# A change to a kernel

A Trainium2 kernel in raw Bass. Each change is traced through the code before it is run; then its result is given, and at the end why.

## The inputs

From the reference program:

~~~python
kernel_name = 'mk_decoder_postln_d1_seqx_r4_0fdf3f'
~~~

The reference program's inputs, by name, type and shape:

~~~text
x: float32 [8, 512, 256]
ctx_512: float32 [8, 1024, 128]
L0_attn_W_qkv: float32 [256, 3072]
L0_attn_RF: float32 [16, 64, 64]
L0_attn_W_out: float32 [1024, 256]
L0_attn_b_out: float32 [256]
L0_xattn_Wk: float32 [256, 256]
L0_xattn_bk: float32 [256]
L0_xattn_Wq: float32 [256, 256]
L0_xattn_bq: float32 [256]
L0_xattn_Wv: float32 [256, 256]
L0_xattn_bv: float32 [256]
L0_xattn_Wck: float32 [128, 256]
L0_xattn_bck: float32 [256]
L0_xattn_Wcq: float32 [256, 256]
L0_xattn_bcq: float32 [256]
L0_xattn_Wcv: float32 [128, 256]
L0_xattn_bcv: float32 [256]
L0_xattn_Wp: float32 [256, 256]
L0_xattn_bp: float32 [256]
L0_ffn_gate_w: float32 [8, 256]
L0_ffn_gate_b: float32 [8]
L0_ffn_w1: float32 [8, 1024, 256]
L0_ffn_b1: float32 [8, 1024]
L0_ffn_w2: float32 [8, 256, 1024]
L0_ffn_b2: float32 [8, 256]
~~~

## The kernel

This version passes the check below. Parts that the changes do not touch are left out, as marked.

~~~python
import numpy as np
import concourse.bass as bass
from concourse import mybir
from contextlib import ExitStack
F32 = mybir.dt.float32
F32R = mybir.dt.float32r
BF16 = mybir.dt.bfloat16
I32 = mybir.dt.int32
U32 = mybir.dt.uint32
ALU = mybir.AluOpType
ACT = mybir.ActivationFunctionType
AX = mybir.AxisListType
P = 128
B, T, C = 8, 512, 256
NT = T // P
KC = C // P
LH, LD = 16, 64
LR = LH * LD
NPAIR = LH // 2
QUAD = 32
NQ = P // QUAD
XH, XD = 16, 16
TC_, CC = 1024, 128
NTC = TC_ // P
# ... lines 25 to 28 left out
SCALE = float(1.0 / np.sqrt(XD))
NEG = -1e30
LOWEST = -3.0e38
HROW = 4 * XD
MROW = HROW // NT
ZW = 32
HG = 2
HP = P // HG
VW = XD + 1
RW = XD + 1
# ... lines 39 to 51 left out
JN = {name: n for n, (name, _, _, _) in enumerate(JOBS)}
WHO = {name: who for name, who, _, _ in JOBS}
SLOT = {name: slot for name, _, slot, _ in JOBS}
FORMER = {name: former for name, _, _, former in JOBS}
HALF = {"x1a": 0, "x1b": 1, "qc1": 0, "q1": 1, "proj0": 0, "proj1": 1}
ACT_AT = {name: sum(who in "AB" for _, who, _, _ in JOBS[:n + 1]) for name, n in JN.items()}
DVE_AT = {name: sum(who in "DB" for _, who, _, _ in JOBS[:n + 1]) for name, n in JN.items()}
# ... lines 59 to 64 left out
HB = 2
PAIRS = XH // HB
SLOTS = 5
EARLY = 2
SLOT_LOADS = [sum(p % SLOTS == i for p in range(PAIRS)) for i in range(SLOTS)]
BANK = 512
MAX_SELF = [[(3, 0)], [(2, 0), (0, 384)], [(1, 0)]]
EXP_SELF = [[(0, 0)], [(1, 0), (3, 384)], [(2, 0)]]
NSELF = len(EXP_SELF)
NU = NSELF + NTC
E_COLS = [512, 512, 256] + [BANK] * NTC
NMU = 2 * NT + len(MAX_SELF)
MBANKS = 3
MAXES = NMU * HB
ERING = 4
# ... lines 80 to 85 stand in the diff
    return slice(half * LD, (half + 1) * LD)
FIRST_PARTS = [("k1", 0), ("qf0", 0), ("qf0", 1), ("qf1", 0), ("qf1", 1)]
PARTS = {"qf0": 2, "qf1": 2, "qf2": 2, "qf3": 2, "kf2": 2}
def heads_order():
    maxima = []
    for p in range(PAIRS):
        maxima += [("max", p, m) for m in range(MAXES)]
    for p in range(PAIRS):
        at = maxima.index(("max", p, MAXES - 1)) + 1 + (ROW_AFTER if p + 1 < PAIRS else 0)
        maxima.insert(at, ("row", p, 0))
    def take(count):
        taken = []
        while maxima and (count or maxima[0][0] == "row"):
# ... lines 99 to 101 left out
    order = []
    for name, part in FIRST_PARTS:
        order += take(3)
        order.append(("part", name, part))
    order += take(MAXES + AHEAD - 3 * len(FIRST_PARTS))
    turns, late = [], []
    steps = PAIRS * NU
    for k in range(0, steps + BEHIND, 2):
        order += take(HB)
        weighed = late + [m for m in (k - BEHIND, k - BEHIND + 1) if m >= 0]
        late = []
        if turns:
            order.append(turns.pop())
        for m in weighed:
            if m % NU == 0 and m and order[-1] == ("keep", m // NU - 1, 0):
                late.append(m)
                continue
            order.append(("weigh", *divmod(m, NU)))
            if m % NU == NU - 1:
                order.append(("keep", m // NU, 0))
                turns.append(("turn", m // NU, 0))
        order += take(HB)
        order += [("exp", *divmod(m, NU)) for m in (k, k + 1) if m < steps]
        order += [("weigh", *divmod(m, NU)) for m in late]
        late = []
# ... lines 127 to 136 stand in the diff
NTILE = (B * T + E * (TILE - 1)) // TILE
assert NTILE % 2 == 1
MORE = T // TILE
CR = C + 1
E_STEPS = 30
NOBODY = float(1 << 20)
BLANKS = 3
GROUP = 512 // TILE
assert NTILE * TILE >= B * T + E * (TILE - 1) - (TILE - 1)
def decoder(nc, x, xT, ctxT, wqkT, wv_l, rf, w_out, b_out, wk, bk, wq, bq, wv, bv, wck, bck, wcq, bcq,
            wcv, bcv, wp, bp, gate_wT, gate_b, w1T, b1p, w2T, b2, ident_d, mask_qk, mask_kq, sel_d, fold_d,
            tri_d, iota_d, number_d, out, nb=B):
    xs = nc.dram_tensor("xs", [NTILE, TILE, CR], F32, kind="Internal").ap()
    ctx = ExitStack()
    with ctx:
# ... lines 152 to 161 left out
        attentions(nc, x, xT, ctxT, wqkT, wv_l, rf, w_out, b_out, wk, bk, wq, bq, wv, bv, wck, bck,
                   wcq, bcq, wcv, bcv, wp, bp, gate_wT, gate_b, w2T, ident_d, mask_qk, mask_kq, sel_d, fold_d,
                   tri_d, iota_d, number_d, ident, eid, w2s, w1s, b1s, w1T, b1p, s_moved, s_w2, s_w, xs, nb)
        experts(nc, ident, eid, w2s, w1s, b1s, s_moved, s_w2, s_w, xs, w1T, b1p, b2, out)
def attentions(nc, x, xT, ctxT, wqkT, wv_l, rf, w_out, b_out, wk, bk, wq, bq, wv, bv, wck, bck,
               wcq, bcq, wcv, bcv, wp, bp, gate_wT, gate_b, w2T, ident_d, mask_qk, mask_kq, sel_d, fold_d,
               tri_d, iota_d, number_d, ident, eid, w2s, w1s, b1s, w1T, b1p, s_moved, s_w2, s_w, xs, nb):
    scr_k = {name: nc.dram_tensor(f"scr_{name}", [PAIRS, HB, XD, 2, w], F32, kind="Internal").ap()
             for name, w in (("k", T), ("kc", TC_))}
    scr_q = {name: nc.dram_tensor(f"scr_{name}", [PAIRS, HB, XD, 2, 2, T], F32, kind="Internal").ap()
             for name in ("q", "qc")}
    ctx = ExitStack()
    with ctx:
        def sb(name, shape, dt=F32):
            return ctx.enter_context(nc.sbuf_tensor(name, shape, dt))
        def sem(name):
            return ctx.enter_context(nc.semaphore(name))
        hk = [sb(f"hk{i}", [P, T + TC_], F32R) for i in range(SLOTS - 1)]
        hq = [sb(f"hq{i}", [P, 2 * T], F32R) for i in range(SLOTS - 1)]
# ... lines 181 to 187 stand in the diff
        wv_s = sb("wv_s", [P, KC, C])
        with nc.sbuf_tensor("den", [P, T], F32) as den, nc.sbuf_tensor("rhi", [P, T], F32R) as rhi, \
                nc.sbuf_tensor("rT", [P, T], F32R) as rT:
            pass
        with nc.sbuf_tensor("whole", [P, len(POOL_LOW), T], F32) as whole:
            pass
        hk.append(sb("hk4", [P, T + TC_], F32R))
        with nc.sbuf_tensor("big_c", [P, 4 * LR], F32) as big_c:
            pass
        vca = sb("vca", [P, NTC, XH, VW])
        es = sb("es", [P, ERING, HB * BANK])
# ... lines 199 to 245 left out
        craw = [sb(f"craw{i}", [P, NT, HB, 3]) for i in range(2)]
# ... lines 247 to 250 left out
        rec = sb("rec", [P, 2 * NT * HB])
        yn = sb("yn", [P, 2 * NT * HB, XD])
        y_s = sb("y_s", [P, NT, C])
        psum01 = y_s[:].rearrange("p i c -> p (i c)")
# ... lines 255 to 285 left out
        ps = [ctx.enter_context(nc.psum_tensor(f"ps{i}", [P, 2 * BANK], F32)) for i in range(4)]
        eslot = [ps[2], ps[3]]
        mbank = [ps[0][:, 0:BANK], ps[0][:, BANK:2 * BANK], ps[1][:, 0:BANK]]
# ... lines 289 to 313 left out
        s_ring = sem("s_ring")
        s_red = sem("s_red")
        s_max = sem("s_max")
        s_mrow = sem("s_mrow")
        s_sc = sem("s_sc")
        s_exp = sem("s_exp")
        s_av = sem("s_av")
        s_cut = sem("s_cut")
        s_vone = sem("s_vone")
# ... lines 323 to 328 stand in the diff
        s_blank = sem("s_blank")
# ... lines 330 to 335 stand in the diff
        WJ = NPAIR // 2
        LOADS = 31
        SEL_DMA = 4 * NQ
        xs_flat = xs.rearrange("t r c -> (t r c)").rearrange("(p n) -> p n", p=P)
        blank = x1[:].rearrange("p i c -> p (i c)")[:, 0:BLANKS * CR]
        NZ = NTILE * TILE // (P * BLANKS)
        assert NZ * P * BLANKS == NTILE * TILE
        @block.sync
        def _(sp):
# ... lines 345 to 365 left out
            const(y_s[:, 0, 0:P], tri_d)
# ... lines 367 to 371 left out
            for s in range(2):
                for a in range(2):
                    for a2 in range(2):
                        half = SWAP[s] ^ a2
                        const(wo[half * LD:(half + 1) * LD, 2 * s + a:NPAIR:4, :], wo_v[s, a, a2])
# ... lines 377 to 381 left out
            for n, src in enumerate((bk, bck, bq, bcq)):
                sp.dma_start(bias_c[:, n, :], src.rearrange("(k p) -> p k", p=P),
                             allow_slow_non_contiguous=True).then_inc(s_const, 16)
            for n, src in enumerate((bv, bcv)):
                sp.dma_start(bv_c[:, n, :], src.rearrange("(k p) -> p k", p=P),
                             allow_slow_non_contiguous=True).then_inc(s_const, 16)
            for dst, src in ((bo_bc, b_out), (bp_bc, bp), (gb_bc, gate_b)):
                const(dst[:], src.rearrange("(a c) -> a c", a=1).broadcast_to([P, dst.shape[1]]))
            sp.wait_ge(s_zsel, 1)
            for q in range(NQ):
                for dup in range(2):
                    for half in range(2):
                        row, head = q * QUAD + 4 * dup + 2 * half, 2 * (half * NQ + q)
                        sp.dma_start(sel_f[row:row + 2], sel_d[head:head + 2]).then_inc(s_sel, 16)
# ... lines 396 to 398 left out
            def store(b, name):
# ... lines 400 to 402 left out
                else:
                    sp.wait_ge(s_low, b * len(POOL_LOW) + (POOL_LOW.index(name) + 1))
                half = slice(int(name[-1]) * PAIRS // 2, (int(name[-1]) + 1) * PAIRS // 2)
                if name[:-1] in scr_k:
                    to = scr_k[name[:-1]][half]
                    sp.dma_start(to.rearrange("p a r w t -> (p a r) w t"),
                                 stage[:, stg, :, at:at + to.shape[-1]].bitcast(F32)).then_inc(s_st[name], 16)
                else:
                    to = scr_q[name[:-1]][half]
# ... lines 412 to 418 left out
            def free_slot(b, p):
                if p >= SLOTS:
                    sp.wait_ge(s_sc, cur(b, NEXP, (p - SLOTS + 1) * NU))
# ... lines 422 to 425 left out
            def load_keys(name, p, at, done):
                src = scr_k[name][p].rearrange("a r w t -> (a r w) t")
                rows, cols = src.shape
                sp.dma_start(hk[p % SLOTS][:, at:at + cols].bitcast(F32),
                             src.unsqueeze(1).broadcast_to([rows, 2, cols])).then_inc(done, 16)
# ... lines 431 to 440 left out
            with sp.Fori(0, nb) as b:
                following = sp.snap((b + 1) % nb)
# ... lines 443 to 449 left out
                for p in range(PAIRS // 2):
# ... lines 451 to 464 left out
                for n in ("qc1", "q1", "k1"):
                    store(b, n)
                sp.sem_inc(s_pace, 1)
                for p in range(EARLY, PAIRS):
                    if p == PAIRS // 2:
                        stored(b, ("kc1", "qc1", "q1", "k1"))
                    if p >= PAIRS // 2:
                        free_slot(b, p)
                        load_cross_keys(p)
# ... lines 474 to 479 stand in the diff
            sp.wait_ge(s_dve, N_DVE * (nb + 1))
            sp.wait_ge(s_eid, nb)
            load_weights(sp, eid, w1s, b1s, w1T, b1p, s_w, 0, 0)
            sp.wait_ge(s_x, (nb + 1) * 32)
            sp.wait_ge(s_ctx, (nb + 1) * 16)
            sp.wait_ge(s_blank, 16 * NZ)
        @block.gpsimd
        def _(pool):
            pool.sem_inc(s_xb, 2)
            pool.sem_inc(s_cut, PAIRS * NSELF)
            nc.gpsimd.iota(rowno[:], [[0, 1]], base=0, channel_multiplier=1).then_inc(s_rows, 1)
# ... lines 491 to 494 left out
            def first_sum():
                nc.gpsimd.tensor_tensor(psum01, phik[:, 0, :], phik[:, 1, :], ALU.add).then_inc(s_psum, 1)
# ... lines 497 to 499 left out
            with pool.Fori(0, nb) as b:
                pool.wait_ge(s_x, (b + 1) * 32)
                pool.wait_ge(s_dve, cur(b, N_DVE, DVE_AT["proj1"] - N_DVE))
                for i in range(NT):
                    last = nc.gpsimd.tensor_tensor(xb[:, i, :], x_s[:, i, :], bo_bc[:], ALU.add)
                last.then_inc(s_xb, 1)
                pool.wait_ge(s_tile, cur(b, NJ, JN["attn1"] + 1))
                pool.sem_inc(s_past, 1)
                nc.gpsimd.memset(vca[:, :, :, XD:VW], 1.0).then_inc(s_vone, 1)
                pool.wait_ge(s_ln, cur(b, 2, 1))
                for i in range(NT):
                    last = nc.gpsimd.tensor_tensor(xb[:, i, :], x1[:, i, 0:C], bp_bc[:], ALU.add)
                last.then_inc(s_xb, 1)
                for n, name in enumerate(POOL_LOW):
                    stg, at, _ = STAGED[name]
# ... lines 515 to 530 stand in the diff
                pool.sem_inc(s_past, 1)
                for i in range(NT):
                    nc.gpsimd.indirect_dma_start(
                        xs_rows, bass.IndirectOffsetOnAxis(slot[:, i:i + 1], 0), x1[:, i, :], None,
                        bounds_check=NTILE * TILE - 1).then_inc(s_moved, 16)
                pool.wait_ge(s_moved, (b + 1) * (NT * 16))
                pool.sem_inc(s_sent, 1)
        @block.tensor
        def _(pe):
            mm, tr = nc.tensor.matmul, nc.tensor.transpose
            pe.sem_inc(s_ring, NRING)
            pe.sem_inc(s_sc, NEXP)
            pe.sem_inc(s_av, NEXP)
# ... lines 544 to 568 left out
            def job(b, name, fill, act=None, dve=None, hold=False):
                fill(ready(b, name, act, dve, hold)).then_inc(s_tile, 1)
            def part(b, name, n, fill):
                last = fill(ready(b, name) if n == 0 else ps[SLOT[name]], (n,))
                if n == PARTS[name] - 1:
                    last.then_inc(s_tile, 1)
            def ring_slot(b, entry):
                n = RING_AT[entry]
                if n >= MBANKS:
# ... lines 578 to 583 stand in the diff
            def max_unit(b, p, m):
                n, a = divmod(m, HB)
                i = p % SLOTS
                if (n, a) == (0, 0):
                    pe.wait_ge(s_cross[i], (b * SLOT_LOADS[i] + (p // SLOTS + 1)) * (2 * 16))
                if (n, a) == (2 * NT, 0):
                    pe.wait_ge(s_self[i], (b * SLOT_LOADS[i] + (p // SLOTS + 1)) * (2 * 16))
                pb, at = ring_slot(b, ("max", p, m)), slice(a * HROW, (a + 1) * HROW)
                if n >= 2 * NT:
                    for t, col in MAX_SELF[n - 2 * NT]:
                        w = (t + 1) * P
                        last = mm(pb[:, col:col + w], hq[i][at, t * P:(t + 1) * P], hk[i][at, 0:w], start=True, stop=True)
                else:
                    t, half = divmod(n, 2)
                    last = mm(pb, hq[i][at, T + t * P:T + (t + 1) * P],
                              hk[i][at, T + half * BANK:T + (half + 1) * BANK], start=True, stop=True)
                last.then_inc(s_ring, 1)
            def maxima_rows(b, p):
                pb = ring_slot(b, ("row", p, 0))
                pe.wait_ge(s_max, cur(b, PAIRS, p + 1))
                tr(pb[:, 0:P], mpad[:], ident[:]).then_inc(s_ring, 1)
            def exp_scores(b, p, n):
                i, k = p % SLOTS, p * NU + n
                if n == 0:
                    pe.wait_ge(s_mrow, cur(b, PAIRS, p + 1))
                if k == 0:
                    pe.wait_ge(s_act, cur(b, N_ACT, ACT_AT["qf1"]))
                pe.wait_ge(s_exp, cur(b, NEXP, k - 1))
                pb = [eslot[k % 2][:, a * BANK:(a + 1) * BANK] for a in range(HB)]
                rows = [slice(a * HROW, (a + 1) * HROW) for a in range(HB)]
                w = int(n >= NSELF)
                neg = [minus[at, w:w + 1].broadcast_to([HROW, P]) for at in rows]
                if n < NSELF:
                    for j, col in EXP_SELF[n]:
                        w = T - j * P
                        for a, at in enumerate(rows):
                            mm(pb[a][:, col:col + w], hk[i][at, j * P:(j + 1) * P], hq[i][at, j * P:T],
                               start=True, stop=False)
                        for a, at in enumerate(rows):
                            last = mm(pb[a][:, col:col + w], neg[a], mrow[p % 2][at, j * P:T], start=False, stop=True)
                else:
                    j = n - NSELF
                    for a, at in enumerate(rows):
                        mm(pb[a], hk[i][at, T + j * P:T + (j + 1) * P], hq[i][at, T:2 * T], start=True, stop=False)
                    for a, at in enumerate(rows):
                        last = mm(pb[a], neg[a], mrow[p % 2][at, :], start=False, stop=True)
                last.then_inc(s_sc, 1)
            def weigh(b, p, n):
                if p == 0 and n == 0:
                    pe.wait_ge(s_vone, b + 1)
                if n == 0:
                    pe.wait_ge(s_keep, cur(b, PAIRS, p))
                e, own = es[:, (p * NU + n) % ERING], n < NSELF
                if own:
                    pe.wait_ge(s_cut, cur(b, PAIRS * NSELF, p * NSELF + n + 1))
                else:
                    pe.wait_ge(s_exp, cur(b, NEXP, p * NU + n + 1))
                z = zbank[:, 0:T // 2] if own else zbank[:, T // 2:T]
                for j, col in (EXP_SELF[n] if own else [(n - NSELF, 0)]):
                    first = j if own else 0
                    for f in range(2):
# ... lines 645 to 647 left out
                        for a in range(HB):
                            at = a * BANK + col + (tiles[0] - first) * P
                            weights = e[:, at:at + P] if len(tiles) == 1 else \
                                e[:, a * BANK + col:a * BANK + col + T].rearrange("p (c f t) -> p c f t", c=2, f=2)[:, :, f, :] \
                                if first == 0 else e[:, at:at + 3 * P].rearrange("p (c t) -> p c t", c=3)[:, 0:3:2, :]
                            row = (f * HB + a) * ZW
                            last = mm(z[row:row + VW, (2 - len(tiles)) * P:2 * P], (va if own else vca)[:, j, p * HB + a, :], weights,
                                      start=n in (0, NSELF), stop=n in (NSELF - 1, NU - 1))
                last.then_inc(s_av, 1)
            def turn_results(b, p):
                pb = ring_slot(b, ("turn", p, 0))
                pe.wait_ge(s_keep, cur(b, PAIRS, p + 1))
                for w in range(2):
                    for c in range(2):
                        col = (w * 2 + c) * P
                        last = tr(pb[:, col:col + P], zk[:, w, c * P:(c + 1) * P], ident[:])
                last.then_inc(s_ring, 1)
# ... lines 665 to 673 left out
            def kfeat(i):
                def fill(t, halves=(0, 1)):
                    for half in halves:
                        for c in range(KC):
                            last = mm(t[:, half * 512:(half + 1) * 512], xT_s[:, c, i * P:(i + 1) * P],
                                      wkf[:, c, half * 512:(half + 1) * 512], start=c == 0, stop=c == KC - 1)
# ... lines 680 to 691 left out
            for c in range(KC):
                last = mm(ps[0][:, 0:C], bv_c[:, 0, c:c + 1].broadcast_to([P, P]), wp_s[:, c, :], start=c == 0, stop=c == KC - 1)
# ... lines 694 to 696 left out
            with pe.Fori(0, nb) as b:
                def gprod(m):
                    def fill(t):
                        for i in range(NT):
                            if m == 0 and i == NT - 1:
                                pe.wait_ge(s_act, cur(b, N_ACT, 0))
                            for half in range(2):
                                last = mm(t[:, half * 512:(half + 1) * 512], x_s[:, i, m * P:(m + 1) * P],
                                          phik[:, i, half * 512:(half + 1) * 512], start=i == 0, stop=i == NT - 1)
# ... lines 706 to 731 left out
                def kcprod(m):
                    def fill(t):
                        for half in range(2):
                            last = mm(t[:, half * 512:(half + 1) * 512], wck_s[:, m * P:(m + 1) * P],
                                      ctxT_s[:, half * 512:(half + 1) * 512], start=True, stop=True)
# ... lines 737 to 764 left out
                def attn(half):
                    def fill(t):
                        for k in range(2):
                            if half == 0 and k == 1:
                                pe.wait_ge(s_act, cur(b, N_ACT, ACT_AT["m1"]))
                                pe.wait_ge(s_dve, cur(b, N_DVE, DVE_AT["bc3"]))
                            for a in range(2):
                                i = 2 * half + a
# ... lines 773 to 789 left out
                def turn(src):
# ... lines 791 to 814 left out
                def rows(src, w, tiles=range(NT)):
                    def fill(t):
                        for n, i in enumerate(tiles):
# ... lines 818 to 825 left out
                job(b, "v", rows(x1T, wv_s))
# ... lines 827 to 829 left out
                for kind, p, n in ORDER:
                    if kind == "max":
                        max_unit(b, p, n)
                    elif kind == "row":
                        maxima_rows(b, p)
                    elif kind == "exp":
                        exp_scores(b, p, n)
                    elif kind == "weigh":
                        weigh(b, p, n)
                    elif kind == "turn":
                        turn_results(b, p)
                    elif p == "k1":
                        job(b, p, proj(wk_s, 1))
                    elif p == "qf0" and n == 0:
                        pe.wait_ge(s_x, (b + 2) * 32)
                        part(b, p, n, qfeat(0))
                    elif kind == "part":
                        part(b, p, n, qfeat(int(p[-1])))
                pe.wait_ge(s_ys, cur(b, PAIRS, PAIRS))
                job(b, "yT", turn(y_s))
                part(b, "qf3", 0, qfeat(3))
                job(b, "proj0", rows(yT_s, wp_s, (0, 1)), act="yT")
                job(b, "proj1", rows(yT_s, wp_s, (2, 3)))
# ... lines 853 to 856 left out
                job(b, "x2T", turn(x1))
# ... lines 858 to 866 left out
                def rank(t):
                    mm(t[:, 0:NT * E], tri[:], onehot[:].rearrange("p i e -> p (i e)"), start=True, stop=False)
                    for i in range(NT - 1):
                        mm(t[:, (i + 1) * E:NT * E], ones[:], onehot[:, i].unsqueeze(1).broadcast_to([P, NT - 1 - i, E]),
                           start=False, stop=i == NT - 2)
                    for i in range(NT):
                        last = mm(t[:, NT * E:(NT + 1) * E], ones[:], onehot[:, i], start=i == 0, stop=i == NT - 1)
                    return last
                job(b, "rank", rank, dve="gate")
                job(b, "kf3", kfeat(3))
        @block.scalar
        def _(act):
# ... lines 879 to 884 stand in the diff
                return nc.scalar.activation(phik[:, i, :], t[:], ACT.Relu)
            for n in range(2 * NQF):
                act.wait_ge(s_early, n + 1)
                (relu_q(n, ps[n]) if n < NQF else relu_k(n - NQF, ps[n - NQF])).then_inc(s_relu, 1)
            act.wait_ge(s_relu, 2 * NQF)
            act.sem_inc(s_act, N_ACT)
            with act.Fori(0, nb) as b:
                def full(name):
                    act.wait_ge(s_tile, cur(b, NJ, JN[name] + 1))
# ... lines 894 to 897 left out
                nc.scalar.activation(g_s[:, 0, :], t[:], ACT.Copy).then_inc(s_act, 1)
# ... lines 899 to 908 left out
                nc.scalar.activation(g_s[:, 1, :], t[:], ACT.Copy).then_inc(s_act, 1)
# ... lines 910 to 912 left out
                nc.scalar.activation(kvh[:], t[:, 0:NPAIR * LD].rearrange("p (j r) -> p j r", j=NPAIR),
                                     ACT.Copy).then_inc(s_act, 1)
                for k in range(2):
                    t = full(f"m{k}")
                    nc.scalar.activation(m_s[:, 4 * k:4 * k + 4, :], t[:].rearrange("p (a c) -> p a c", a=4),
                                         ACT.Copy).then_inc(s_act, 1)
                for k in range(2):
                    t = full(f"vc{k}")
                    nc.scalar.activation(vca[:, 4 * k:4 * k + 4, :, 0:XD], t[:].rearrange("p (a h d) -> p a h d", a=4, h=XH),
                                         ACT.Copy).then_inc(s_act, 1)
                high_part("kc1", 1, 1, TC_)
                nc.scalar.activation(x1T[:, 0, :], full("x1a"), ACT.Copy).then_inc(s_act, 1)
# ... lines 925 to 928 left out
                nc.scalar.activation(va[:, :, :, 0:XD], t[:].rearrange("p (i h d) -> p i h d", i=NT, h=XH),
                                     ACT.Copy).then_inc(s_act, 1)
                def whole_part(name, bias_n):
                    t = full(name)
                    high_part(name, bias_n, 1, T, last=False)
                    nc.scalar.activation(whole[:, POOL_LOW.index(name), :], t[:, 0:T], ACT.Identity,
# ... lines 935 to 937 left out
                def maxima_rows(p):
                    n = RING_AT["row", p, 0]
                    act.wait_ge(s_ring, cur(b, NRING, n + 1))
                    if p >= 2:
                        act.wait_ge(s_sc, cur(b, NEXP, (p - 1) * NU))
                    for t in range(NT):
                        last = nc.scalar.activation(mrow[p % 2][:, t * P:(t + 1) * P], mbank[n % MBANKS][:, 0:P],
                                                    ACT.Copy, scale=inblock[:, t:t + 1])
                    last.then_inc(s_mrow, 1)
                def exp_unit(p, n):
                    w, k = E_COLS[n], p * NU + n
                    act.wait_ge(s_sc, cur(b, NEXP, k + 1))
                    act.wait_ge(s_av, cur(b, NEXP, k + 1 - ERING))
                    nc.scalar.activation(es[:, k % ERING, :].rearrange("p (a c) -> p a c", a=HB)[:, :, 0:w],
                                         eslot[k % 2][:].rearrange("p (a c) -> p a c", a=HB)[:, :, 0:w],
                                         ACT.Exp, scale=SCALE).then_inc(s_exp, 1)
                def keep(p):
                    act.wait_ge(s_av, cur(b, NEXP, (p + 1) * NU))
# ... lines 956 to 964 stand in the diff
                        keep(p)
                    elif p == "k1":
                        whole_part("k1", 0)
                    elif kind == "part" and n == 1:
                        relu_q(int(p[-1]), full(p)).then_inc(s_act, 1)
                t = full("yT")
                nc.scalar.activation(yT_s, t[:].rearrange("p (c t) -> p c t", c=KC), ACT.Copy).then_inc(s_act, 1)
                relu_q(3, full("qf3")).then_inc(s_act, 1)
                for n in LAST_STAGED:
                    act.wait_ge(s_st[n], cur(b, ST[n], ST[n]))
                for i in range(2):
                    relu_k(i, full(f"kf{i}")).then_inc(s_act, 1)
                t = full("x2T")
                nc.scalar.activation(x1T[:], t[:].rearrange("p (c t) -> p c t", c=KC), ACT.Copy).then_inc(s_act, 1)
                for i in range(2, NT):
                    relu_k(i, full(f"kf{i}")).then_inc(s_act, 1)
        @block.vector
# ... lines 982 to 988 stand in the diff
            dve.sem_inc(s_ys, PAIRS)
            v.memset(rfbd, 0.0).then_inc(s_zrf, 1)
            v.memset(sel_f, 0.0).then_inc(s_zsel, 1)
            v.memset(blank, 0.0)
            v.memset(mpad[:], 0.0)
            v.memset(ksbd[:], 0.0)
            v.memset(onescol[:], 1.0)
            v.memset(va[:], 1.0)
            v.memset(ones[:], 1.0)
# ... lines 998 to 1009 left out
            for n, w in enumerate((wqf, wkf)):
# ... lines 1011 to 1016 left out
            v.tensor_copy(tri[:], y_s[:, 0, 0:P])
            v.tensor_copy(upto[:, 0:B * NT], iota[:])
            v.tensor_scalar(upto[:, B * NT:NTILE], iota[:, 0:NTILE - B * NT], float(B * NT), None, ALU.add)
            v.tensor_scalar(full_at[:], iota[:, 0:MORE], float(TILE), None, ALU.mult)
            v.tensor_tensor(below[:], iota[:, 0:E + 1].unsqueeze(2).broadcast_to([P, E + 1, E]),
                            iota[:, 0:E].unsqueeze(1).broadcast_to([P, E + 1, E]), ALU.is_gt)
            v.reduce_sum(minus_f[:], ident[:].rearrange("p (b c) -> p c b", c=MROW)[:, 0:2, :], AX.X)
            v.reduce_sum(inblock[:], ident[:].rearrange("p (a t c) -> p t a c", a=HB, t=NT), AX.XY)
            v.tensor_tensor(bv_c[:, 0, :], bv_c[:, 0, :], bv_c[:, 1, :], ALU.add).then_inc(s_fold, 1)
# ... lines 1026 to 1030 left out
            v.tensor_scalar(minus[:], minus_f[:], -1.0, None, ALU.mult)
            v.tensor_scalar(lowrow[:], rowin[:], 4.0, -1.0, ALU.is_ge, ALU.mult).then_inc(s_rows, 1)
            dve.wait_ge(s_rows, 3)
            dve.wait_ge(s_early, 2 * NQF + 1)
            v.tensor_tensor(bp_bc[:], ps[0][:, 0:C], bp_bc[:], ALU.add).then_inc(s_fold, 1)
            dve.wait_ge(s_fold, 2)
            dve.sem_inc(s_dve, N_DVE)
            def other_sums(psums):
                v.tensor_tensor(psum23, phik[:, 2, :], phik[:, 3, :], ALU.add).then_inc(s_psum, 1)
                dve.wait_ge(s_psum, psums)
                v.tensor_tensor(psum01, psum01, psum23, ALU.add).then_inc(s_psum, 1)
            dve.wait_ge(s_relu, 2 * NQF)
            other_sums(2)
            with dve.Fori(0, nb) as b:
                def step(ins):
                    steps[0] += 1
                    ins.then_inc(s_dstep, 1)
                    dve.wait_ge(s_dstep, b * NSTEP + steps[0])
# ... lines 1049 to 1055 left out
                for a in range(2):
                    for dup in range(2):
                        col, part = 4 * dup + a, slice(a * LD, (a + 1) * LD)
                        last = v.tensor_copy(kcols[part, :, col:col + (NQ - 1) * QUAD + 1:QUAD],
# ... lines 1060 to 1062 left out
                step(v.tensor_scalar(den[:], t[:, 0:T], STAB, None, ALU.add))
                step(v.reciprocal(den[:], den[:]))
                step(v.tensor_copy(rhi[:], den[:]))
                v.scalar_tensor_tensor(rT[:], rhi[:].bitcast(F32), lowrow[:, 0:1], den[:], ALU.mult, ALU.add).then_inc(s_dve, 1)
                def low_part(name, bias_n, m, w):
# ... lines 1068 to 1070 left out
                    for c in range(0, w, 512):
                        last = v.scalar_tensor_tensor(stage[:, stg, 1, at + c:at + c + 512], t[:, c:c + 512],
                                                      bias_c[:, bias_n, m:m + 1],
                                                      stage[:, stg, 0, at + c:at + c + 512].bitcast(F32), ALU.add, ALU.subtract)
                    last.then_inc(s_dve, 1)
                for k in range(4):
# ... lines 1077 to 1079 left out
                    v.tensor_tensor(phiq[:, 2 * k:2 * k + 2, :], phiq[:, 2 * k:2 * k + 2, :],
                                    t[:].rearrange("p (a t) -> p a t", a=2), ALU.mult).then_inc(s_dve, 1)
                def residual(name, half, apart=C):
                    t = full(name)
                    i = slice(2 * half, 2 * half + 2)
                    v.tensor_tensor(r_s[:, i, :], t[:, 0:2 * apart].rearrange("p (i c) -> p i c", i=2)[:, :, 0:C], xb[:, i, :],
                                    ALU.add).then_inc(s_dve, 1)
                    dve.wait_ge(s_dve, cur(b, N_DVE, DVE_AT[name]))
                    for i in range(2 * half, 2 * half + 2):
# ... lines 1089 to 1095 left out
                dve.wait_ge(s_sent, b + 1)
                dve.wait_ge(s_blank, 16 * NZ)
                v.tensor_copy(x1[:, :, C], number[:, bass.ds(b * NT, NT)])
                layer_norm()
                low_part("kc1", 1, 1, TC_)
                v.tensor_copy(x1T[:, 1, :], full("x1b")).then_inc(s_dve, 1)
                low_part("qc0", 3, 0, T)
                low_part("q0", 2, 0, T)
                low_part("k0", 0, 0, T)
# ... lines 1105 to 1110 stand in the diff
                        dve.sem_inc(s_held, 1)
                        for t, col in MAX_SELF[n - 2 * NT]:
                            own = pb[:, col:col + (t + 1) * P]
                            last = v.tensor_tensor_reduce(own, own, causal[:, (NT - 1 - t) * P:NT * P], 1.0, LOWEST,
                                                          ALU.add, ALU.max, craw[p % 2][:, t, a:a + 1, 2])
                    else:
# ... lines 1117 to 1146 stand in the diff
                layer_norm()
                t = full("gate")
                step(v.tensor_tensor(lg[:], t[:, 0:NT * E].rearrange("p (i e) -> p i e", i=NT),
                                     gb_bc[:].unsqueeze(1).broadcast_to([P, NT, E]), ALU.add))
                step(v.reduce_max(lmax[:], lg[:], AX.X))
                step(v.tensor_tensor(lw[:], lg[:], lmax[:].unsqueeze(2).broadcast_to([P, NT, E]), ALU.is_ge))
                step(v.tensor_tensor(lw[:], lw[:], rank8[:].unsqueeze(1).broadcast_to([P, NT, E]), ALU.mult))
                step(v.reduce_max(lmax[:], lw[:], AX.X))
                v.tensor_tensor(onehot[:], lw[:], lmax[:].unsqueeze(2).broadcast_to([P, NT, E]),
# ... lines 1156 to 1160 left out
                def by_tile(of):
                    return of[:].unsqueeze(1).broadcast_to([P, NT, E])
                step(v.tensor_tensor(over[:], total, room[:], ALU.subtract))
                step(v.tensor_tensor(more[:], over[:].unsqueeze(2).broadcast_to([P, E, MORE]),
                                     full_at[:].unsqueeze(1).broadcast_to([P, E, MORE]), ALU.is_gt))
                step(v.reduce_sum(fresh[:], more[:], AX.X))
                step(v.tensor_tensor(prior[:], below[:], fresh[:].unsqueeze(1).broadcast_to([P, E + 1, E]), ALU.mult))
                step(v.reduce_sum(first[:], prior[:], AX.X))
                step(v.tensor_scalar(first[:], first[:], used[:, 0:1], None, ALU.add))
                step(v.scalar_tensor_tensor(anew[:], first[:, 0:E], float(TILE), room[:], ALU.mult, ALU.subtract))
                step(v.tensor_tensor(apart[:], place[:], anew[:], ALU.subtract))
                step(v.tensor_tensor(where[:], within, by_tile(room), ALU.is_lt))
                step(v.tensor_tensor(where[:], where[:], by_tile(apart), ALU.mult))
                step(v.tensor_tensor(where[:], where[:], by_tile(anew), ALU.add))
                step(v.tensor_tensor(where[:], where[:], within, ALU.add))
                step(v.tensor_tensor(where[:], where[:], onehot[:], ALU.mult))
                step(v.reduce_sum(slotf[:], where[:], AX.X))
                v.tensor_copy(slot[:], slotf[:]).then_inc(s_route, 1)
                step(v.tensor_tensor(begun, upto[:].unsqueeze(2).broadcast_to([P, NTILE, E]),
                                     first[:, 0:E].unsqueeze(1).broadcast_to([P, NTILE, E]), ALU.is_ge))
                v.tensor_scalar(known[:], upto[:], used[:, 0:1], None, ALU.is_lt)
                step(v.reduce_sum(newer[:], begun, AX.X))
                step(v.tensor_tensor(owner[:], owner[:], newer[:], ALU.subtract))
                step(v.tensor_tensor(owner[:], owner[:], known[:], ALU.mult))
                step(v.tensor_tensor(owner[:], owner[:], newer[:], ALU.add))
                v.tensor_scalar(eid[:], owner[:], 1.0, None, ALU.subtract).then_inc(s_eid, 1)
                step(v.scalar_tensor_tensor(apart[:], over[:], 0.0, apart[:], ALU.is_le, ALU.mult))
                step(v.tensor_tensor(place[:], apart[:], anew[:], ALU.add))
                v.scalar_tensor_tensor(room[:], fresh[:], float(TILE), over[:], ALU.mult, ALU.subtract)
                v.tensor_copy(used[:], first[:, E:E + 1])
                step(v.tensor_tensor(place[:], place[:], total, ALU.add))
                dve.wait_ge(s_act, cur(b, N_ACT, N_ACT))
                other_sums(cur(b, 3, 2))
            assert steps[0] == NSTEP, steps[0]
def layer_norm_steps(v, step, src, dst, stats, mv, nwt, nwi, done, n=NT):
    even, odd = stats[:, :, 1:3], stats[:, :, 4:6]
    v.tensor_tensor(mv[:, 0:2, :].rearrange("p w i -> p i w"), even, odd, ALU.add)
    step(v.tensor_tensor(mv[:, 2, :], stats[:, :, 1], stats[:, :, 4], ALU.subtract))
    v.tensor_scalar(mv[:, 0, :], mv[:, 0, :], 0.5, None, ALU.mult)
    v.tensor_scalar(mv[:, 1, :], mv[:, 1, :], 1.0 / C, LN_EPS, ALU.mult, ALU.add)
    step(v.scalar_tensor_tensor(mv[:, 3, :], mv[:, 2, :], 0.25, mv[:, 2, :], ALU.mult, ALU.mult))
    ve = nwt[:, 0, :]
    step(v.tensor_tensor(ve, mv[:, 1, :], mv[:, 3, :], ALU.add))
    step(v.tensor_scalar(nwi[:, 0, :], ve.bitcast(I32), 1, None, ALU.logical_shift_right))
    step(v.tensor_scalar(nwi[:, 1, :], nwi[:, 0, :], -1.0, float(0x5F3759DF), ALU.mult, ALU.add))
    y0 = nwi[:, 1, :].bitcast(F32)
    for k in range(3):
        a, t2, y1 = nwt[:, 1, :], nwt[:, 2, :], nwt[:, 3 + k % 2, :]
        step(v.scalar_tensor_tensor(a, y0, -0.5, y0, ALU.mult, ALU.mult))
        step(v.tensor_tensor(t2, a, ve, ALU.mult))
        step(v.scalar_tensor_tensor(y1, t2, 1.5, y0, ALU.add, ALU.mult))
        y0 = y1
    for i in range(n):
        last = v.tensor_scalar(dst[:, i, :], src[:, i, :], mv[:, 0, i:i + 1], y0[:, i:i + 1],
                               ALU.subtract, ALU.mult)
# ... lines 1216 to 1221 left out
def experts(nc, ident, eid, w2s, w1s, b1s, s_moved, s_w2, s_w, xs, w1T, b1p, b2, out):
    ctx = ExitStack()
    with ctx:
        def sb(name, shape, dt=F32):
            return ctx.enter_context(nc.sbuf_tensor(name, shape, dt))
        def sem(name):
            return ctx.enter_context(nc.semaphore(name))
# ... lines 1229 to 1233 left out
        base = [sb(f"base{i}", [P, TH, C]) for i in range(2)]
# ... lines 1235 to 1244 left out
        py = [ctx.enter_context(nc.psum_tensor(f"py{i}", [P, TH, 512], F32)) for i in range(2)]
        s_pace = sem("e_pace")
        s_past = sem("e_past")
# ... lines 1248 to 1260 left out
        block = ctx.enter_context(nc.Block())
        NH2 = NHC // GROUP
        IN_DMA, W2_DMA = 16, E * 16
        @block.sync
        def _(sp):
# ... lines 1266 to 1269 left out
            sp.dma_start(b2s[:], b2.rearrange("e c -> (e c)").unsqueeze(0).broadcast_to([P, E * C])).then_inc(s_b2, 16)
# ... lines 1271 to 1284 left out
        @block.gpsimd
        def _(pool):
# ... lines 1287 to 1290 left out
            def begin(t, i, landed, former=None):
# ... lines 1292 to 1294 left out
                nc.gpsimd.tensor_tensor(base[i][:], xin[i][:, :, 0:C],
                                        b2s[:, bass.ds(e * C, C)].unsqueeze(1).broadcast_to([P, TH, C]), ALU.add)
                if former is not None:
                    pool.wait_ge(s_out[i], former)
                    pool.sem_inc(s_sent, 1)
                nc.gpsimd.tensor_copy(home[i][:], xin[i][:, :, C]).then_inc(s_base, 1)
            def send(t, i):
                pool.wait_ge(s_base, t + 2)
                pool.sem_inc(s_past, 1)
                pool.wait_ge(s_ln, t + 1)
                pool.sem_inc(s_past, 1)
# ... lines 1306 to 1323 left out
        @block.tensor
        def _(pe):
# ... lines 1326 to 1328 left out
            def turn(i):
# ... lines 1330 to 1334 left out
            turn(0)
            pe.wait_ge(s_w2, W2_DMA)
            def tile(tt, i, more=True):
# ... lines 1338 to 1349 left out
                if more:
                    pe.wait_ge(s_in[1 - i], tt * IN_DMA + (i + 1) * IN_DMA)
                    turn(1 - i)
# ... lines 1353 to 1364 left out
        @block.scalar
        def _(act):
            act.sem_inc(s_ha, 2 * NH2)
            def copy_turned(i):
                nc.scalar.activation(xinT[i][:], px[:, 0:KC * TILE].rearrange("p (k t) -> p k t", k=KC), ACT.Copy).then_inc(s_xc, 1)
# ... lines 1370 to 1386 left out
        @block.vector
        def _(dve):
# ... lines 1389 to 1391 left out
            def tile(tt, i):
# ... lines 1393 to 1398 left out
                v.tensor_tensor(yr[:], py[i][:, :, 0:C], base[i][:], ALU.add).then_inc(s_yr, 1)
# ... lines 1400 to 1414 left out
def kernel(**inputs):
# ... lines 1416 to 1431 left out
    at = np.arange(P)
# ... lines 1433 to 1439 left out
    for q in range(HG):
        for d in range(VW):
            a["fold"][q * HP + d, q * RW + d % RW] = 1
    a["tri"] = (at[:, None] < at[None, :]).astype(np.float32)
    a["iota"] = np.ascontiguousarray(np.broadcast_to(np.arange(B * NT, dtype=np.float32), (P, B * NT)))
# ... lines 1445 to 1447 left out
    for name in _ORDER:
        arrays[f"in_{name}"] = c(a[name])
        args.append(nc.dram_tensor(f"in_{name}", a[name].shape, mybir.dt.from_np(a[name].dtype), kind="ExternalInput").ap())
    args.append(nc.dram_tensor("out_0", (B, T, C), F32, kind="ExternalOutput").ap())
    decoder(nc, *args)
    r = _run(nc, [arrays], core_ids=[0])
    return r.results[0]["out_0"]
~~~

## The check

Each version is built for the chip and then run in the instruction-level simulator with its race detector on. The run must end, and the outputs must be finite and agree with the reference within bounds. A version can fail by a data race, a semaphore race, a deadlock, NaN or inf, wrong values, a read of memory that it has not written, or a refusal by the build. The simulator fills memory that was never written with NaN and refuses most reads of bytes that still belong to an earlier tile. The race detector takes semaphore waits and drains, with what follows from them, as order. Queue order serves between TensorE's matmuls and transposes, except in the row-tile case below; on another engine it does not order a compute instruction's write after an earlier compute instruction's read, whatever the distance. It also counts as data races, when nothing orders them, two engines on one PSUM bank and 32-partition quadrant, reads included; two matmuls from different row tiles of one tiling mode into one bank and quadrant; and two Pool instructions in which different Q7 cores both read or both write the same 16 partitions, the cores being counted from each operand's start partition. A wait on an engine's compute instruction covers its earlier compute instructions. Most reads of SBUF or PSUM bytes last written under another tensor's name are refused, padding included.

## Change 1, to the kernel above

~~~diff
--- before.py
+++ after.py
@@ -80,6 +80,7 @@
 AHEAD = 6
 ROW_AFTER = 4
 BEHIND = 4
+LATER = 2
 SWAP = (0, 1)
 def head_half(j, a):
     half = a ^ SWAP[j % 4 // 2]
@@ -127,10 +128,19 @@
     assert not maxima
     return order + [("part", "qf2", 0)] + turns + [("part", "qf2", 1)]
 ORDER = heads_order()
+def reciprocals_later():
+    order = [e for e in ORDER if e[0] in ("max", "turn")]
+    for p in range(PAIRS - 1):
+        at = order.index(("turn", p, 0))
+        order.insert(min(at + 1 + LATER, len(order)), order[at])
+        del order[at]
+    return order
+DVE_ORDER = reciprocals_later()
 RING = [e for e in ORDER if e[0] in ("max", "row", "turn")]
 RING_AT = {e: n for n, e in enumerate(RING)}
-NRING, NRED = len(RING), sum(e[0] != "row" for e in RING)
-RED_AT = {e: sum(f[0] != "row" for f in RING[:n + 1]) for n, e in enumerate(RING)}
+NRING, NRED = len(RING), sum(e[0] == "max" for e in RING) + 1
+LAST_TURN = ("turn", PAIRS - 1, 0)
+RED_AT = {e: sum(f[0] == "max" or f == LAST_TURN for f in RING[:n + 1]) for n, e in enumerate(RING)}
 NEXP = PAIRS * NU
 TILE = 128
 TH = TILE // P
@@ -181,7 +191,8 @@
         va = sb("va", [P, NT, XH, VW])
         mrow = [sb(f"mrow{i}", [P, T], F32R) for i in range(2)]
         mpad = sb("mpad", [P, P])
-        sb("spare", [P, (NT - 1) * P])
+        zt = sb("zt", [P, 2 * NT * HB, VW])
+        sb("spare", [P, (NT - 1) * P - 2 * NT * HB * VW])
         wq_s = sb("wq_s", [P, KC, C])
         wk_s = sb("wk_s", [P, KC, C])
         wcq_s = sb("wcq_s", [P, KC, C])
@@ -323,6 +334,9 @@
         s_past = sem("s_past")
         s_psum = sem("s_psum")
         s_keep = sem("s_keep")
+        s_zt = sem("s_zt")
+        s_rec = sem("s_rec")
+        s_yn = sem("s_yn")
         s_ys = sem("s_ys")
         s_pace = sem("s_pace")
         s_held = sem("s_held")
@@ -330,6 +344,11 @@
         s_sent = sem("s_sent")
         s_route = sem("s_route")
         s_eid = sem("s_eid")
+        def maxima_of(p):
+            raw = [craw[p % 2][:, :, :, w] for w in range(3)]
+            return raw, mpad[:].rearrange("p (a t c) -> p t a c", a=HB, t=NT)
+        def sums_of():
+            return yn[:].rearrange("p (w t a) d -> p w t (a d)", w=2, t=NT)
         def cur(b, per, k):
             return b * per + (per + k)
         block = ctx.enter_context(nc.Block())
@@ -474,6 +493,7 @@
                     load_cross_queries(p)
                     load_self(p)
             sp.wait_ge(s_av, NEXP * (nb + 1))
+            sp.wait_ge(s_ys, PAIRS * (nb + 1))
             for e in range(E):
                 sp.dma_start(w2s[:, e * NHC * C:(e + 1) * NHC * C].rearrange("p (k c) -> p k c", k=NHC),
                              w2T[e].rearrange("(k p) c -> p k c", p=P)).then_inc(s_w2, 16)
@@ -515,16 +535,40 @@
                     pool.wait_ge(s_act, cur(b, N_ACT, ACT_AT[name]))
                     nc.gpsimd.tensor_tensor(stage[:, stg, 1, at:at + T], whole[:, n, :],
                                             stage[:, stg, 0, at:at + T].bitcast(F32), ALU.subtract).then_inc(s_low, 1)
-                for p in range(PAIRS):
-                    for n in range(NSELF):
-                        k = p * NU + n
-                        pool.wait_ge(s_exp, cur(b, NEXP, k + 1))
-                        pool.sem_inc(s_past, 1)
-                        for j, col in EXP_SELF[n]:
-                            block = es[:, k % ERING, :].rearrange("p (a c) -> p a c", a=HB)[:, :, col:col + P]
-                            last = nc.gpsimd.affine_select(block, block, [[0, HB], [1, P]], ALU.is_ge, 0.0, base=0,
-                                                           channel_multiplier=-1)
-                        last.then_inc(s_cut, 1)
+                def cut(p, n):
+                    k = p * NU + n
+                    pool.wait_ge(s_exp, cur(b, NEXP, k + 1))
+                    pool.sem_inc(s_past, 1)
+                    for j, col in EXP_SELF[n]:
+                        block = es[:, k % ERING, :].rearrange("p (a c) -> p a c", a=HB)[:, :, col:col + P]
+                        last = nc.gpsimd.affine_select(block, block, [[0, HB], [1, P]], ALU.is_ge, 0.0, base=0,
+                                                       channel_multiplier=-1)
+                    last.then_inc(s_cut, 1)
+                def pad(p):
+                    pool.wait_ge(s_red, cur(b, NRED, RED_AT["max", p, MAXES - 1]))
+                    pool.sem_inc(s_past, 1)
+                    pool.wait_ge(s_ring, cur(b, NRING, RING_AT["row", p - 1, 0] + 1))
+                    pool.sem_inc(s_past, 1)
+                    raw, rows = maxima_of(p)
+                    nc.gpsimd.tensor_copy(rows[:, :, :, 0], raw[2])
+                    nc.gpsimd.tensor_tensor(rows[:, :, :, 1], raw[0], raw[1], ALU.max).then_inc(s_max, 1)
+                def results(p):
+                    pool.wait_ge(s_rec, b * (PAIRS - 1) + (p + 1))
+                    pool.sem_inc(s_past, 1)
+                    nc.gpsimd.tensor_tensor(yn[:], zt[:, :, 0:XD], rec[:].unsqueeze(2).broadcast_to([P, 2 * NT * HB, XD]),
+                                            ALU.mult).then_inc(s_yn, 1)
+                    pool.wait_ge(s_yn, b * (PAIRS - 1) + (p + 1))
+                    pool.sem_inc(s_past, 1)
+                    rows = sums_of()
+                    nc.gpsimd.tensor_tensor(y_s[:, :, p * HB * XD:(p + 1) * HB * XD], rows[:, 0], rows[:, 1],
+                                            ALU.add).then_inc(s_ys, 1)
+                for kind, p, n in ORDER:
+                    if kind == "exp" and n < NSELF:
+                        cut(p, n)
+                    elif kind == "turn" and p < PAIRS - 1:
+                        results(p)
+                    elif kind == "max" and p and n == MAXES - 1:
+                        pad(p)
                 pool.wait_ge(s_act, cur(b, N_ACT, ACT_AT["kf1"]))
                 first_sum()
                 pool.wait_ge(s_route, b + 1)
@@ -578,6 +622,8 @@
                     kind, p, _ = former = RING[n - MBANKS]
                     if kind == "row":
                         pe.wait_ge(s_mrow, cur(b, PAIRS, p + 1))
+                    elif kind == "turn" and former != LAST_TURN:
+                        pe.wait_ge(s_zt, cur(b, PAIRS - 1, p + 1))
                     else:
                         pe.wait_ge(s_red, cur(b, NRED, RED_AT[former]))
                 return mbank[n % MBANKS]
@@ -879,6 +925,7 @@
             act.sem_inc(s_mrow, PAIRS)
             act.sem_inc(s_exp, NEXP)
             act.sem_inc(s_keep, PAIRS)
+            act.sem_inc(s_zt, PAIRS - 1)
             def relu_q(i, t):
                 return nc.scalar.activation(phiq[:, 2 * i:2 * i + 2, :], t[:].rearrange("p (a t) -> p a t", a=2), ACT.Relu)
             def relu_k(i, t):
@@ -956,9 +1003,17 @@
                     if p:
                         act.wait_ge(s_ring, cur(b, NRING, RING_AT["turn", p - 1, 0] + 1))
                     nc.scalar.activation(zk[:].rearrange("p w t -> p (w t)"), zbank, ACT.Copy).then_inc(s_keep, 1)
+                def turned(p):
+                    s = RING_AT["turn", p, 0]
+                    act.wait_ge(s_ring, cur(b, NRING, s + 1))
+                    act.wait_ge(s_ys, cur(b, PAIRS, p))
+                    tv = mbank[s % MBANKS].rearrange("p (n d) -> p n d", d=ZW)
+                    nc.scalar.activation(zt[:], tv[:, :, 0:VW], ACT.Copy).then_inc(s_zt, 1)
                 for kind, p, n in ORDER:
                     if kind == "row":
                         maxima_rows(p)
+                    elif kind == "turn" and p < PAIRS - 1:
+                        turned(p)
                     elif kind == "exp":
                         exp_unit(p, n)
                     elif kind == "keep":
@@ -982,7 +1037,7 @@
         def _(dve):
             v = nc.vector
             steps = [0]
-            NSTEP = 70
+            NSTEP = 70 - (PAIRS - 1)
             dve.sem_inc(s_ln, 2)
             dve.sem_inc(s_red, NRED)
             dve.sem_inc(s_max, PAIRS)
@@ -1105,6 +1160,8 @@
                 def reduce(p, m):
                     s = RING_AT["max", p, m]
                     n, a = divmod(m, HB)
+                    if m == 0:
+                        dve.wait_ge(s_max, cur(b, PAIRS, max(p - 1, 0)))
                     dve.wait_ge(s_ring, cur(b, NRING, s + 1))
                     pb = mbank[s % MBANKS]
                     if n >= 2 * NT:
@@ -1117,30 +1174,34 @@
                         t, half = divmod(n, 2)
                         last = v.reduce_max(craw[p % 2][:, t, a:a + 1, half], pb, AX.X)
                     last.then_inc(s_red, 1)
-                    if m == MAXES - 1:
+                    if m == MAXES - 1 and p == 0:
                         dve.wait_ge(s_red, cur(b, NRED, RED_AT["max", p, m]))
-                        if p:
-                            dve.wait_ge(s_ring, cur(b, NRING, RING_AT["row", p - 1, 0] + 1))
-                        raw = [craw[p % 2][:, :, :, w] for w in range(3)]
-                        rows = mpad[:].rearrange("p (a t c) -> p t a c", a=HB, t=NT)
+                        raw, rows = maxima_of(p)
                         v.tensor_copy(rows[:, :, :, 0], raw[2])
                         v.tensor_tensor(rows[:, :, :, 1], raw[0], raw[1], ALU.max).then_inc(s_max, 1)
-                def results(p):
+                def reciprocals(p):
+                    dve.wait_ge(s_zt, cur(b, PAIRS - 1, p + 1))
+                    v.reciprocal(rec[:], zt[:, :, XD]).then_inc(s_rec, 1)
+                def last_results():
+                    p = PAIRS - 1
                     s = RING_AT["turn", p, 0]
+                    dve.wait_ge(s_ys, cur(b, PAIRS, p))
                     dve.wait_ge(s_ring, cur(b, NRING, s + 1))
                     tv = mbank[s % MBANKS].rearrange("p (n d) -> p n d", d=ZW)
                     step(v.reciprocal(rec[:], tv[:, :, XD]))
                     v.tensor_tensor(yn[:], tv[:, :, 0:XD], rec[:].unsqueeze(2).broadcast_to([P, 2 * NT * HB, XD]),
                                     ALU.mult).then_inc(s_red, 1)
                     dve.wait_ge(s_red, cur(b, NRED, RED_AT["turn", p, 0]))
-                    rows = yn[:].rearrange("p (w t a) d -> p w t (a d)", w=2, t=NT)
+                    rows = sums_of()
                     v.tensor_tensor(y_s[:, :, p * HB * XD:(p + 1) * HB * XD], rows[:, 0], rows[:, 1], ALU.add).then_inc(s_ys, 1)
                     dve.wait_ge(s_ys, cur(b, PAIRS, p + 1))
-                for kind, p, n in ORDER:
+                for kind, p, n in DVE_ORDER:
                     if kind == "max":
                         reduce(p, n)
+                    elif kind == "turn" and p == PAIRS - 1:
+                        last_results()
                     elif kind == "turn":
-                        results(p)
+                        reciprocals(p)
                 dve.wait_ge(s_xb, cur(b, 2, 2))
                 residual("proj0", 0)
                 residual("proj1", 1)
~~~

### Trace

1. The hunks, in the diff's order.
 - `LATER = 2`: a constant.
 - `reciprocals_later`, `DVE_ORDER`: a new order for DVE from the "max" and "turn" entries. `NRED` and `RED_AT` now count maxima plus the last turn only.
 - `zt` [P, 16, 17] is taken from `spare`.
 - New semaphores `s_zt`, `s_rec`, `s_yn`.
 - Helpers `maxima_of` and `sums_of` give views of `craw`, `mpad`, `yn`.
 - sync: one more wait, on `s_ys`.
 - Pool: the loop of cuts becomes `cut`, `pad`, `results`, walked in `ORDER`.
 - PE `ring_slot`: the slot of a turn other than the last is released by `s_zt`.
 - ACT: seeds `s_zt`; `turned(p)` copies the PSUM turn bank to `zt`.
 - DVE: `NSTEP` falls by 7; a wait on `s_max` at m == 0; the pad stays only for p == 0; `reciprocals` and `last_results`; the walk uses `DVE_ORDER`.

2. Space and shape. HB = 2 and NT = 4, so 2*NT*HB = 16 and `zt` has 16*17 = 272 columns. `spare` becomes 384 - 272 = 112, so the sum is the same 384. In `turned`, a bank of 512 columns splits as n = 16, d = 32, and `[:, :, 0:VW]` is 16 by 17, as `zt` is. ACT may read PSUM. Pool's new operands are `craw`, `mpad`, `zt`, `rec`, `yn` and `y_s`, all made by `sb`, so no Pool operand is in PSUM, which the Trainium skill's PSUM page forbids. This closes.

3. `s_max` has two incrementing engines now. Can a wait be met by the wrong increment? DVE increments for p = 0. Pool's `pad(1)` first waits on `s_red` at the last maximum of p = 1, which DVE issues after its pad of p = 0, so its increment follows. Later pads follow one another on Pool. For the next trip, `reduce(0, 0)` waits `cur(b, PAIRS, 0)`, that is b*8 + 8, which needs all eight of the earlier trip. The increments are in one order. The count closes.

4. `craw` reuse. `reduce(p, 0)` waits `cur(b, PAIRS, max(p - 1, 0))`. At p = 3 this asks two pads, 0 and 1, so `craw[1]` has been read by `pad(1)`. At p = 2 it asks one, so `craw[0]` is free. At p = 0 it asks all of the trip before. `mpad` is rewritten by `pad(p)` only after `RING_AT["row", p - 1, 0] + 1`. For p = 0, DVE has waited on a `s_ring` value of a later transpose or matmul, past the row of pair 7. Both close.

5. `zt`, `rec`, `yn`. ACT's `turned(p)` waits `s_ys` at `cur(b, PAIRS, p)`, so Pool has finished with `zt`, `rec` and `yn` of pair p - 1. DVE's `reciprocals(p)` waits `s_zt` at p + 1, after that. Pool's `results(p)` waits `s_rec`, writes `yn`, waits its own `s_yn` and reads `yn`. Chain per pair: `s_ring`, `s_zt`, `s_rec`, `s_yn`, `s_ys`. Values at b = 0, p = 0: `s_zt` 7 + 1 = 8, `s_rec` 1, `s_yn` 1, `s_ys` 8 + 1 = 9. The data orders close, provided every DVE reciprocal is issued when the chain needs it.

6. That proviso is the question: where does `DVE_ORDER` put each reciprocal? First the counts of `ORDER`. NU = 3 + 8 = 11, steps = 8*11 = 88, NMU = 8 + 3 = 11, MAXES = 22, so there are 8*22 = 176 maxima. Before the loop, 15 + (22 + 6 - 15) = 28 are taken. Each trip of the loop calls `take(HB)` twice, 4 maxima. The remaining 148 take 37 trips, so the last maxima go at k = 72. The body of `take` is partly left out; even if the 8 rows were counted too, 156 / 4 = 39 trips ends at k = 76.

7. The turns. `keep` of pair p stands after weigh m = 11p + 10, which is weighed at k - 4 or k - 3, and its turn is popped at the next trip.
 - Pair 0: m = 10, k = 14 - 1 rounded to the trip with k - 4 = 10, k = 14; turn at k = 16.
 - Pair 5: m = 65 = k - 3, k = 68; turn at k = 70, with maxima still following.
 - Pair 6: m = 76 = k - 4, k = 80; turn at k = 82.
 - Pair 7: m = 87 = k - 3, k = 90, the last trip of `range(0, 92, 2)`; its turn stays in `turns` and is added by `return order + [("part", "qf2", 0)] + turns + ...`.

 For pair 0 the wording is simply k - 4 = 10, so k = 14.

8. The filtered list keeps only "max" and "turn". By step 6 no maximum comes after k = 76, so its tail is (turn 6), (turn 7). The "part", "weigh", "exp" and "keep" entries that separate them in `ORDER` are filtered out.

9. The move at p = 6, which `range(PAIRS - 1)` includes. With length L, `at` = L - 2. `min(at + 1 + LATER, len(order))` = min(L + 1, L) = L, so a copy of turn 6 is appended after turn 7. `del order[at]` removes the earlier one. The tail becomes (turn 7), (turn 6). For pair 0 to 5 the same move only goes past maxima: turn 5 at k = 70 has further maxima from the takes of that trip and the next, so it stays before turn 6.

10. Run DVE at that tail, b = 0. Entry turn 7 calls `last_results`, whose first line is `dve.wait_ge(s_ys, cur(b, PAIRS, p))` with p = 7: 0 + 8 + 7 = 15. `s_ys` was seeded with 8 and Pool has added one each for pairs 0 to 5, giving 14. The fifteenth must come from Pool's `results(6)`.

11. Pool's `results(6)` begins `pool.wait_ge(s_rec, b * (PAIRS - 1) + (p + 1))`, that is 7. `s_rec` has one incrementing line, `v.reciprocal(rec[:], zt[:, :, XD]).then_inc(s_rec, 1)`, done for pairs 0 to 5: value 6. The seventh is `reciprocals(6)`, behind DVE's blocked wait in DVE's own queue. DVE waits on Pool and Pool on DVE, and no other printed line increments either semaphore inside the loop. The cycle is closed and independent of timing.

12. Could anything earlier stop it otherwise? Middle trip, turn 0 at k = 16: PE then issues weighs 12 and 13, both own or cross units of earlier exps, whose cuts stand before `results(0)` in Pool's walk; then two maxima, which DVE reduces before `reciprocals(0)`. The ring slot of the turn is released by `s_zt` from ACT, which needs `s_ring` of that turn and `s_ys` of the previous pair. No stall there. `s_red` stays in step, since the moved turns no longer count and the maxima keep their order.

13. Weighing. The new memory accesses are ordered by the semaphore chain, and the sizes fit. The fault is the reordering at the end of the first batch: reciprocal 6 is placed behind `last_results`, which needs it. It is met on every schedule. Forecast: the kernel stops in a deadlock between DVE and Pool.

Verdict before the run: it deadlocks (chance of passing: 3 in 100).

### Result

The version was refused by the build.

~~~text
AssertionError: tensor_tensor on nc.gpsimd: max with in0 dt.float32, in1 dt.float32 and out dt.float32 has no Pool-engine datapath: with a floating-point out the Pool engine runs only pow, or add, subtract and mult on floating-point inputs (neuron-cc: NCC_IBIR766 "the Pool engine only supports pow/add/subtract/mult for float TensorTensor", or NCC_IXCG966 / NCC_IXCG083 when in0 is a 32- or 64-bit integer); use nc.vector.tensor_tensor
  line 172, in decoder: attentions(nc, x, xT, ctxT, wqkT, wv_l, rf, w_out, b_out, wk, bk, wq, bq, wv, bv, wck, bck,
  line 506, in attentions: @block.gpsimd
  line 571, in _: pad(p)
  line 554, in pad: nc.gpsimd.tensor_tensor(rows[:, :, :, 1], raw[0], raw[1], ALU.max).then_inc(s_max, 1)
~~~

## Trying a fix

The message refuses `max` on float32 in `nc.gpsimd.tensor_tensor`: Pool has only pow, add, subtract and mult there. The change moved this line from DVE into Pool's `pad`, run for pairs 1 to 7. A repair can compute max(raw[0], raw[1]) elsewhere. DVE already owns both halves; cross maxima end at m = 2*8 - 1 = 15, so before m = 21 DVE can fold `raw[0]` in place. Pool's existing wait for m = 21 covers that fold, and its `pad` then only copies, so Pool keeps the `mpad` writes. The other Pool operations printed are mult and add. The refusal also hid the cycle of trace steps 9 to 11: `reciprocals(6)` goes behind `last_results`. Bounding each insertion by the next turn's index cures it.

~~~diff
--- before.py
+++ after.py
@@ -133,5 +133,5 @@
     for p in range(PAIRS - 1):
         at = order.index(("turn", p, 0))
-        order.insert(min(at + 1 + LATER, len(order)), order[at])
+        order.insert(min(at + 1 + LATER, order.index(("turn", p + 1, 0))), order[at])
         del order[at]
     return order
@@ -552,5 +552,5 @@
                     raw, rows = maxima_of(p)
                     nc.gpsimd.tensor_copy(rows[:, :, :, 0], raw[2])
-                    nc.gpsimd.tensor_tensor(rows[:, :, :, 1], raw[0], raw[1], ALU.max).then_inc(s_max, 1)
+                    nc.gpsimd.tensor_copy(rows[:, :, :, 1], raw[0]).then_inc(s_max, 1)
                 def results(p):
                     pool.wait_ge(s_rec, b * (PAIRS - 1) + (p + 1))
@@ -1163,4 +1163,8 @@
                     if m == 0:
                         dve.wait_ge(s_max, cur(b, PAIRS, max(p - 1, 0)))
+                    if p and m == MAXES - 1:
+                        dve.wait_ge(s_red, cur(b, NRED, RED_AT["max", p, 2 * NT * HB - 1]))
+                        raw = maxima_of(p)[0]
+                        v.tensor_tensor(raw[0], raw[0], raw[1], ALU.max)
                     dve.wait_ge(s_ring, cur(b, NRING, s + 1))
                     pb = mbank[s % MBANKS]
~~~

Pool now only copies in `pad`, and DVE's fold precedes the reduction whose `s_red` count Pool awaits. The `s_max` wait at m = 0 keeps both `craw` buffers from being rewritten early. No semaphore total, `NSTEP` or space changes. Turn 6 stays before turn 7, so `s_rec` reaches 7. The remaining risk is a race or refusal in the new Pool and ACT chain that the build stop hid; the printed waits appear to order it. Chance of passing: 80 in 100.

The patched version passed the check.

The run confirms that the three hunks together let the build and the simulated run finish without error; none was tested alone, and the patched version was not run on a chip. The patch cures the fault. It gives up the Pool maximum: DVE folds it after one more `s_red` wait. The fold could also stand at m = 16. The cause's "The other Pool operations printed are mult and add" is false: `stage` uses `ALU.subtract`, and `affine_select` is printed too.

## Why change 1 failed

The rule that decides the case comes from the message: with a floating-point output, an elementwise operation between two tensors runs on Pool only if it is pow, add, subtract or mult. No order of events matters, because the build stops while it traces the Pool body. Before the change the same maximum stood on the Vector engine, as `v.tensor_tensor(..., ALU.max)`.

The deadlock that the trace named lies behind this refusal and was never run. Its rule: in one engine's queue, an instruction may not stand behind a wait whose count another engine can reach only after that instruction has run.

On a chip. The build refuses this version, so no program exists and nothing reaches a chip.

The trace in hindsight. Step 2 went wrong. It tested Pool's new operands for memory only ("no Pool operand is in PSUM") and closed, without looking at the operation of each moved instruction. The diff shows `v.tensor_tensor(..., ALU.max)` becoming `nc.gpsimd.tensor_tensor(..., ALU.max)`, and `craw` and `mpad` are made by `sb` with its default F32, so engine, operation and dtype were all printed. Given the Pool rule, that check would have found the refusal.

Steps 3 and 4 then treated `pad` as code that runs and checked only its semaphore counts and buffer reuse.

The deciding steps 8 to 10 hold. Step 11's "no other printed line increments either semaphore inside the loop" overlooks `last_results`, which also ends in `.then_inc(s_ys, 1)`; that line stands behind DVE's blocked wait, so the cycle holds. It follows from the printed code, provided that `take`, whose body is partly left out, takes as many maxima as it is asked for, but it was not run; the patched version bounds the insertion and passed. Step 13 ranked the cycle first, though the build refuses earlier. Step 7's "14 - 1 rounded" is a slip that its closing line corrects.

To carry over. When a change moves elementwise work from `nc.vector` to `nc.gpsimd`, check each moved instruction's ALU operation and dtypes against what Pool runs, as well as its memories and semaphores: a float32 `tensor_tensor` with `ALU.max` is refused there.
